# A change to a kernel

A Trainium2 kernel in Tile for eight cores. Each change is traced through the code before it is run; then its result is given, and at the end why.

## The inputs

From the reference program:

~~~python
kernel_name = 'mk_xattn_ffn_d1_seqx_r2_27e98e'
~~~

The reference program's inputs, by name, type and shape, before any split over the cores:

~~~text
x: bfloat16 [1, 4096, 512]
ctx_1024: bfloat16 [1, 3202, 512]
L0_xattn_Wq: bfloat16 [512, 512]
L0_xattn_bq: bfloat16 [512]
L0_xattn_Wk: bfloat16 [512, 512]
L0_xattn_bk: bfloat16 [512]
L0_xattn_Wv: bfloat16 [512, 512]
L0_xattn_bv: bfloat16 [512]
L0_xattn_Wo: bfloat16 [512, 512]
L0_xattn_bo: bfloat16 [512]
L0_ffn_W_experts: bfloat16 [8, 512, 512]
L0_ffn_b_experts: bfloat16 [8, 512]
L0_ffn_W_router: bfloat16 [8, 512]
L0_ffn_b_router: bfloat16 [8]
~~~

## The kernel

This version passes the check below. Parts that the changes do not touch are left out, as marked.

~~~python
import numpy as np
import concourse.bass as bass
from concourse import mybir
BF = mybir.dt.bfloat16
F32 = mybir.dt.float32
AF = mybir.ActivationFunctionType
OP = mybir.AluOpType
PSUM = bass.MemoryType.PSUM
D = 512
NK = 4
H = 16
E = 32
HG = 4
S = 3202
SH = 384
REP = S - 8 * SH
NX = REP - 128
SQ = SH // 2
NB = 4
SCALE = 1.0 / float(np.sqrt(E))
EPS = 1e-5
NEXP = 8
GROUP = 3
LAG = 2
FIRST = 6
NEAR = 1
PER = 4.7
TURNS = 37
START = 2.25
DENSE = 1500
FILL = 512
SAFE = 60.0
QMAX, KMAX = 19.0, 25.0
WARM = 9
def input_shard_spec():
    return {
        "x": (None, ("core_a", "core_b", "hbm"), None),
        "L0_ffn_W_experts": (("core_a", "core_b", "hbm"), None, None),
    }
def _consts():
    ident = np.eye(128, dtype=np.float32)
    m2 = np.zeros((128, HG, H), np.float32)
    for p in range(128):
        for g in range(HG):
            m2[p, g, 4 * g + p // 32] = 1.0
    c1 = np.concatenate([ident, m2.reshape(128, 64)], axis=1)
    vm = np.zeros((32, 512), np.float32)
    for r in range(32):
        vm[r, 32 * (r // 2):32 * (r // 2) + 32] = 1.0
    return c1, vm
def kernel(tc, ins, outs):
# ... lines 52 to 55 left out
    ET = mybir.EngineType
    AX = mybir.AxisListType.X
    c1_np, vm_np = _consts()
    with tc.tile_pool(name="cst", bufs=1) as cst, \
            tc.tile_pool(name="big", bufs=1) as big, \
            tc.tile_pool(name="pp", bufs=10) as pp, \
            tc.tile_pool(name="wk", bufs=2) as wk:
        xq = big.tile([128, 4, D], BF, name="xq")
# ... lines 64 to 66 left out
        c1f = cst.tile([128, 192], BF, name="c1f")
        nc.gpsimd.dma_start(out=c1f[:], in_=nc.inline_tensor(c1_np, name="c1tab")[:])
        ident = c1f[:, 0:128]
        xo = big.tile([128, 4, D], BF, name="xo")
# ... lines 71 to 73 left out
        xe = big.tile([NX, D], BF, name="xe")
        nc.scalar.dma_start(out=xe[:], in_=ctx[0, 8 * SH + 128:S, :])
        wk_t = cst.tile([128, NK, D], BF, name="wk_t")
        nc.sync.dma_start(out=wk_t[:], in_=ins["L0_xattn_Wk"].rearrange("(k p) o -> p k o", p=128))
        bk_r = cst.tile([1, D], BF, name="bk_r")
        nc.gpsimd.dma_start(out=bk_r[:], in_=ins["L0_xattn_bk"].rearrange("(a o) -> a o", a=1))
        bq16 = cst.tile([16, 4, E], BF, name="bq16")
        nc.gpsimd.dma_start(out=bq16[:], in_=ins["L0_xattn_bq"].rearrange("(h a e) -> h a e", a=1, e=E).to_broadcast([16, 4, E]))
        wk_own = cst.tile([128, NK, 2 * E], BF, name="wk_own")
        nc.sync.dma_start(out=wk_own[:], in_=ins["L0_xattn_Wk"].rearrange("(k p) o -> p k o", p=128)[:, :, bass.ds(pid * (2 * E), 2 * E)])
        bk_own = cst.tile([1, 2 * E], BF, name="bk_own")
        nc.sync.dma_start(out=bk_own[:], in_=ins["L0_xattn_bk"][bass.ds(pid * (2 * E), 2 * E)].rearrange("(a o) -> a o", a=1))
        wq_t = cst.tile([128, NK, D], BF, name="wq_t")
        nc.sync.dma_start(out=wq_t[:], in_=ins["L0_xattn_Wq"].rearrange("(k p) o -> p k o", p=128))
        rept = cst.tile([64, 2, 4, E], BF, name="rept")
        wv_t = cst.tile([128, NK, D], BF, name="wv_t")
        nc.sync.dma_start(out=wv_t[:], in_=ins["L0_xattn_Wv"].rearrange("(k p) o -> p k o", p=128))
        bvb = cst.tile([128, D], BF, name="bvb")
        nc.gpsimd.dma_start(out=bvb[:], in_=ins["L0_xattn_bv"].rearrange("(a o) -> a o", a=1).to_broadcast([128, D]))
        wv_own = cst.tile([128, NK, 2 * E], BF, name="wv_own")
        nc.sync.dma_start(out=wv_own[:], in_=ins["L0_xattn_Wv"].rearrange("(k p) o -> p k o", p=128)[:, :, bass.ds(pid * (2 * E), 2 * E)])
        bv_own = cst.tile([128, 2 * E], BF, name="bv_own")
        nc.sync.dma_start(out=bv_own[:], in_=ins["L0_xattn_bv"][bass.ds(pid * (2 * E), 2 * E)].rearrange("(a o) -> a o", a=1).to_broadcast([128, 2 * E]))
        vmask = cst.tile([32, D], BF, name="vmask")
        nc.gpsimd.dma_start(out=vmask[:], in_=nc.inline_tensor(vm_np, name="vmtab")[:])
        wraw = big.tile([128, NK, D], BF, name="wraw")
        xb = big.tile([128, NB, D], BF, name="xb")
        wo_t = cst.tile([128, NK, D], BF, name="wo_t")
        bo_r = cst.tile([1, D], BF, name="bo_r")
        wr = cst.tile([8, D], BF, name="wr")
        br_r = cst.tile([1, NEXP], BF, name="br_r")
        be_t = cst.tile([8, D], BF, name="be_t")
        def late_loads():
            for dst, corner, src in (
                (wraw[:], wraw[0:1, 0, 0:1], ins["L0_ffn_W_experts"][0].rearrange("(t p) i -> p t i", p=128)),
                (wr[:], wr[0:1, 0:1], ins["L0_ffn_W_router"][:, :]),
                (xb[:], xb[0:1, 0, 0:1], x[0].rearrange("(t p) d -> p t d", p=128)),
                (wo_t[:], wo_t[0:1, 0, 0:1], ins["L0_xattn_Wo"].rearrange("(k p) o -> p k o", p=128)),
                (bo_r[:], bo_r[0:1, 0:1], ins["L0_xattn_bo"].rearrange("(a o) -> a o", a=1)),
                (br_r[:], br_r[0:1, 0:1], ins["L0_ffn_b_router"].rearrange("(a o) -> a o", a=1)),
                (be_t[:], be_t[0:1, 0:1], ins["L0_ffn_b_experts"][:, :]),
            ):
                nc.vector.memset(corner, 0.0)
                nc.sync.dma_start(out=dst, in_=src)
        zw = cst.tile([128, 512], BF, name="zw")
        nc.vector.memset(zw[:], 0.0)
        neghalf = cst.tile([128, 4], F32, name="neghalf")
        nc.vector.memset(neghalf[:], -0.5)
        ones32 = cst.tile([128, 32], BF, name="ones32")
        nc.vector.memset(ones32[:], 1.0)
        ones_w = cst.tile([1, SH], BF, name="ones_w")
        nc.vector.memset(ones_w[:], 1.0)
        ones_r = ones_w[:, 0:128]
        limits = cst.tile([1, 2], F32, name="limits")
        nc.vector.memset(limits[:, 0:1], QMAX ** 2)
        nc.vector.memset(limits[:, 1:2], KMAX ** 2)
        KR = [big.tile([64, 8, SQ], BF, name=f"KR{h}") for h in range(2)]
        VA = [big.tile([128, 8, 3, E], BF, name=f"VA{h}") for h in range(2)]
        QR = [big.tile([128, 8, 4, 32], BF, name=f"QR{h}") for h in range(2)]
        WA = big.tile([128, 8, NK, D], BF, name="WA")
        YA = [nc.dram_tensor(f"ya{b}", [8, 128, D], BF) for b in range(NB - 1)]
        YA += [big.tile([128, 8, D // 2], BF, name=f"YA3{h}") for h in range(2)]
        k_own = [big.tile([64, 8, SQ], BF, name=f"k_own{h}") for h in range(2)]
        v_own = [big.tile([128, 3, 8 * E], BF, name=f"v_own{h}") for h in range(2)]
        VX = big.tile([128, 2 * E], BF, name="VX")
        VE = big.tile([32, 2 * E], BF, name="VE")
        q_own = [big.tile([128, 8, 128], BF, name=f"q_own{h}") for h in range(2)]
        wt_own = big.tile([128, NK, D], BF, name="wt_own")
        cT = big.tile([128, NK, SH + REP], BF, name="cT")
        KT = big.tile([128, 2, 25 * 128], BF, name="KT")
        kbd = big.tile([128, 2, HG, 32], BF, name="kbd")
        vbd = big.tile([32, 2, D], BF, name="vbd")
        pex = big.tile([32, NB, 128], BF, name="pex")
        cex = big.tile([128, NK, 32], BF, name="cex")
        xT = big.tile([128, NK, 4, 128], BF, name="xT")
        wrT = cst.tile([128, NK, NEXP], BF, name="wrT")
        bqf = cst.tile([128, H], F32, name="bqf")
# ... lines 151 to 153 left out
        blocks = cst.tile([128, 4, 32], BF, name="blocks")
        qm = cst.tile([128, 4, 32], BF, name="qm")
        ql_max = cst.tile([128, 1], F32, name="ql_max")
        QF = [big.tile([128, 8, 4, 32], BF, name=f"QF{h}") for h in range(2)]
        far = cst.tile([128, 4], BF, name="far")
        unsafe = cst.tile([1, 32], BF, name="unsafe")
        everyone = cst.tile([1, 8, 32], BF, name="everyone")
        redo = cst.tile([1, 1], mybir.dt.int32, name="redo")
        YX = nc.dram_tensor("yx", [8, 128, NB * D], BF)
# ... lines 163 to 166 left out
        ) as cc, tc.manual_schedule(engines={ET.PE, ET.Activation, ET.DVE}):
            def share(dst, src, sem, **pat):
                inc = cc.remote_dma_broadcast_einops(dst, src, remote_sem=cc.sems[sem], **pat)
                cc.wait_inc(cc.sems[sem], inc, acquire=[dst])
            def copy(eng, dst, src):
                if eng == 0:
                    nc.scalar.activation(dst, src, AF.Copy)
                else:
                    nc.vector.tensor_copy(dst, src)
            def k_pair(hh, c, kp):
                for k in range(NK + 1):
                    for u in range(4):
                        col = (2 * (c + u // 2) + hh) * E
                        nc.tensor.matmul(
                            kp[32 * u:32 * u + 32, :],
                            lhsT=wk_t[:, k, col:col + E] if k < NK else bk_r[:, col:col + E],
                            rhs=cT[:, k, (u % 2) * SQ:(u % 2 + 1) * SQ] if k < NK else ones_w[:, 0:SQ], start=(k == 0), stop=(k == NK))
            def k_own_copy(hh, c, kp, engs):
                for d in range(2):
                    copy(engs[d], k_own[hh][:, c + d:c + 4:2, :], kp[64 * d:64 * d + 64, :, :])
            def k_replicated(hh, alloc, eng):
# ... lines 188 to 195 left out
                kex = wk.tile([128, NX], BF, name="kex")
# ... lines 197 to 202 left out
            def v_replicated(alloc):
                vp = alloc([128, 2, 2 * E])
                kinds = ((VX, 128, cT[:, :, SH:SH + 128]), (VE, 32, cex[:]))
                for j, (dst, rows, src) in enumerate(kinds):
                    for k in range(NK):
                        nc.tensor.matmul(vp[0:rows, j, :], lhsT=src[:, k, :], rhs=wv_own[:, k, :], start=(k == 0), stop=(k == NK - 1))
                for j, (dst, rows, src) in enumerate(kinds):
                    nc.vector.tensor_tensor(dst[:], vp[0:rows, j, :], bv_own[0:rows, :], OP.add)
            def q_heads(hh, c0, n, alloc):
                qp = alloc([128, n, 128])
                for c in range(c0, c0 + n):
                    h = 2 * c + hh
                    for k in range(NK):
                        for i in range(4):
                            nc.tensor.matmul(qp[32 * i:32 * i + 32, c - c0, :], lhsT=wq_t[:, k, h * E:(h + 1) * E], rhs=xT[:, k, i, :], start=(k == 0), stop=(k == NK - 1))
                bias = bqf[:].rearrange("p (c h) -> p h c", h=2)[:, hh, c0:c0 + n]
                nc.vector.tensor_tensor(q_own[hh][:, c0:c0 + n, :], qp[:], bias.unsqueeze(2).to_broadcast([128, n, 128]), OP.add)
            def v_tile(hh, t, alloc):
                vp = alloc([128, 8 * E])
                for k in range(NK):
                    nc.tensor.matmul(
                        vp[:].rearrange("p (c e) -> p c e", e=E),
                        lhsT=cT[:, k, t * 128:(t + 1) * 128],
                        rhs=wv_t[:, k, :].rearrange("p (c h e) -> p h c e", h=2, e=E)[:, hh], start=(k == 0), stop=(k == NK - 1))
                nc.vector.tensor_tensor(
                    v_own[hh][:, t, :].rearrange("p (c e) -> p c e", e=E), vp[:].rearrange("p (c e) -> p c e", e=E),
                    bvb[:].rearrange("p (c h e) -> p h c e", h=2, e=E)[:, hh], OP.add)
            def share_k(hh):
                share(KR[hh][:], k_own[hh][:], 4 * hh, rearrange="R p S f -> S p R f")
            def share_q(hh):
                share(QR[hh][:].rearrange("p r g q -> p r (g q)"), q_own[hh][:], 4 * hh + 1, rearrange="R p S f -> S p R f")
            def share_v(hh):
                share(VA[hh][:], v_own[hh][:], 4 * hh + 2, rearrange="R p t (S f) -> S p R t f")
            def query(rows, b, g, src):
                return src[b // 2][rows, 4 * (b % 2):4 * (b % 2) + 4, g, :]
            def replicate(hh, r, alloc, eng):
                kp = alloc([128, SH])
                for u in range(2):
                    nc.tensor.matmul(kp[:, u * SQ:(u + 1) * SQ], lhsT=rept[:, u].rearrange("p i e -> p (i e)"), rhs=KR[hh][:, r, :], start=True, stop=True)
                copy(eng, KT[:, hh, r * SH:(r + 1) * SH], kp[:])
            def spread_v(hh):
                nc.vector.tensor_tensor(
                    vbd[:, hh].rearrange("p (j d) -> p j d", d=E),
                    VE[:, hh * E:(hh + 1) * E].unsqueeze(1).to_broadcast([32, H, E]),
                    vmask[:].rearrange("p (j d) -> p j d", d=E), OP.mult)
            def square_keys(hh, square):
                nc.gpsimd.memset(xsq, 0.0)
                square(ksq, KR[hh][:].rearrange("p r s -> p (r s)"))
                for n, rest in ((0, KT[0:32, hh, 8 * SH:8 * SH + 128]), (128, kbd[0:32, hh, 0, :])):
                    square(xsq[:, n:n + rest.shape[1]], rest)
            def square_pool(dst, src):
                nc.gpsimd.tensor_tensor(dst, src, src, OP.mult)
            def square_act(dst, src):
                nc.scalar.activation(dst, src, AF.Square)
            def square_queries(hh):
                square_pool(qsq, QR[hh][:].rearrange("p r g q -> p (r g q)"))
            head = c1f[:, 128:132]
            def far_keys(hh, t):
                for c in range(12):
                    nc.tensor.matmul(t[:, 2 * c:2 * c + 2], lhsT=ksq[:, c * 128:(c + 1) * 128], rhs=head[0:64, 0:2], start=True, stop=True)
                for c in range(2):
                    nc.tensor.matmul(t[:, 24 + c:25 + c], lhsT=xsq[:, c * 128:(c + 1) * 128], rhs=head[0:32, 0:1], start=True, stop=True)
                nc.vector.tensor_reduce(far[:, 2 * hh + 1:2 * hh + 2], t[:, 0:26], AX, OP.max)
            def far_queries(hh, t):
                for c in range(8):
                    nc.tensor.matmul(t[:, 4 * c:4 * c + 4], lhsT=qsq[:, c * 128:(c + 1) * 128], rhs=head, start=True, stop=True)
                nc.vector.tensor_reduce(far[:, 2 * hh:2 * hh + 1], t[:, 0:32], AX, OP.max)
            def farthest(col, n, t):
                for j in range(n):
                    nc.tensor.matmul(t[:, j, :], lhsT=far[:, col + j:col + j + 1], rhs=ident, start=True, stop=True)
                sq = wk.tile([1, 2], F32, name="sq")
                nc.vector.tensor_reduce(sq[:, 0:n], t[:, 0:n, :], AX, OP.max)
                return sq
            def set_queries(hh, okb, t):
                nc.tensor.matmul(t[:], lhsT=ones_r, rhs=okb[:], start=True, stop=True)
                okc = wk.tile([128, 1], F32, name="okc")
                nc.vector.tensor_copy(okc[:], t[:])
                nc.vector.tensor_scalar(QF[hh][:], QR[hh][:], okc[:], None, OP.mult)
            def bound_test(hh, t):
                sq = farthest(2 * hh, 2, t)
                ok = wk.tile([1, 4], F32, name="ok")
                nc.vector.tensor_tensor(ok[:, 0:2], sq[:], limits[:], OP.is_le)
                nc.vector.tensor_tensor(ok[:, 2:3], sq[:, 0:1], sq[:, 1:2], OP.mult)
                nc.vector.scalar_tensor_tensor(ok[:, 3:4], ok[:, 2:3], (SAFE / SCALE) ** 2, ok[:, 0:1], OP.is_le, OP.mult)
                okb = wk.tile([1, 1], BF, name="okb")
                nc.vector.tensor_tensor(okb[:], ok[:, 3:4], ok[:, 1:2], OP.mult)
                nc.vector.tensor_scalar(unsafe[:, hh:hh + 1], okb[:], -1.0, 1.0, OP.mult, OP.add)
                return okb
            with tc.tile_pool(name="ps0", bufs=1, space=PSUM) as ps0:
                spots = [0]
                def alloc0(shape, dt=F32):
                    spots[0] += 1
                    return ps0.tile(shape, dt, name=f"ps{(spots[0] - 1) % 6}")
                scr = wk.tile([128, 1], F32, name="scr")
                nc.scalar.activation(scr[:], neghalf[:, 0:1], AF.Exp)
                wps = ps0.tile([128, 512], F32, name="kpa1")
                for i in range(WARM):
                    nc.tensor.matmul(wps[:], lhsT=zw[:, 0:128], rhs=zw[:], start=True, stop=True)
                def transpose_rows(src, rows, dst, eng):
                    tp = alloc0([128, NK, 128], BF)
                    for k in range(NK):
                        nc.tensor.transpose(tp[:, k, 0:rows], src[:, k * 128:(k + 1) * 128], ident[0:rows, 0:rows])
                    copy(eng, dst, tp[:, :, 0:rows])
                st4 = wk.tile([128, 4, 6], F32, name="st4", bufs=1)
# ... lines 307 to 315 left out
                mv4 = wk.tile([128, 4, 2], F32, name="mv4", bufs=1)
                for i in range(4):
                    nc.vector.bn_aggr(mv4[:, i, :], st4[:, i, :])
                ve4 = wk.tile([128, 4], F32, name="ve4", bufs=1)
                nc.vector.tensor_scalar(ve4[:], mv4[:, :, 1], EPS, None, OP.add)
                rs4 = wk.tile([128, 4], F32, name="rs4", bufs=1)
# ... lines 322 to 327 left out
                kpa = [ps0.tile([128, 2, SQ], F32, name=f"kpa{h}", bufs=1) for h in range(2)]
# ... lines 329 to 347 left out
                for r in range(8):
                    if r == 3:
                        far_keys(0, ps0.tile([128, 64], F32, name="kpa0"))
                    if r == 5:
                        sq = farthest(1, 1, ps0.tile([1, 2, 128], F32, name="kpa1"))
                    replicate(0, r, lambda shape: ps0.tile(shape, F32, name=spot[r]), int(r in (1, 3)))
                okk = wk.tile([1, 1], BF, name="okk", bufs=1)
                nc.vector.tensor_tensor(okk[:], sq[:, 0:1], limits[:, 1:2], OP.is_le)
                kpm = ps0.tile([128, 1], F32, name="kpa0")
                nc.tensor.matmul(kpm[:], lhsT=ones_r, rhs=okk[:], start=True, stop=True)
                first = query(slice(0, 128), 0, 0, QR)
                fsq = wk.tile([128, 4, 32], BF, name="fsq", bufs=1)
                nc.vector.tensor_tensor(fsq[:], first, first, OP.mult)
                ql = ps0.tile([128, 128], F32, name="ps2")
# ... lines 362 to 364 left out
                v_tile(0, 0, lambda shape: ps0.tile(shape, F32, name="ps5"))
            with tc.tile_pool(name="psr", bufs=1, space=PSUM, reuse_waits="tile") as psr:
                def misc(shape, dt=F32):
                    if state["last bank"]:
                        return state["last bank"](shape, dt)
                    return psr.tile(shape, dt, name=f"bank{(state['pair'] + 1) % 2}")
                quartets = []
                for b in range(NB):
                    for pair in range(2):
# ... lines 374 to 376 left out
                        if pair == 0:
                            quartets.append((b, None, None))
                units = [(m, i) for m in range(len(quartets)) for i in range(4)]
                groups = [units[k:k + GROUP] for k in range(0, len(units), GROUP)]
                acc = {}
                state = {"pair": -1, "last": -1, "n": -1, "open": False, "last bank": None, "busy": -9, "hold": -1}
                miscq = []
                def later(delay, fn, length=1, wait=0, light=False):
                    miscq.append((delay, fn, length, state["n"] + wait, light))
                def value(kt, hh):
                    return VA[hh][:, kt // 3, kt % 3, :] if kt < 24 else VX[:, hh * E:(hh + 1) * E]
                def part(m, c):
                    b, pair, pay = quartets[m]
                    if pair is None:
                        return 24, c
                    return 4 * pay[1] + c, 2 * pair + pay[0]
                def emit_extra(hh):
                    t = misc([32, 2, 128])
                    for bb in range(2):
                        for g in range(HG):
                            nc.tensor.matmul(t[:, bb, :], lhsT=kbd[:, hh, g, :], rhs=query(slice(0, 128), 2 * hh + bb, g, QF), start=(bb == 0 and g == 0), stop=(g == HG - 1), skip_group_check=True)
                    nc.scalar.activation(pex[:, 2 * hh:2 * hh + 2, :], t[:], AF.Exp, scale=SCALE)
                def emit_scores(n, us, idle):
                    s = psr.tile([128, GROUP, 512], F32, name="s", bufs=2)
# ... lines 401 to 410 left out
                    p = pp.tile([128, GROUP, 512], BF, name="p")
                    k = len(us)
                    nc.scalar.activation(p[:, 0:k, :], s[:, 0:k, :], AF.Exp, scale=SCALE)
                    ph = pp.tile([128, GROUP, 256], BF, name="ph", bufs=9)
# ... lines 415 to 418 left out
                def start_pair(b, pair):
                    while state["open"]:
                        miscq.pop(0)[1]()
                    state["pair"] += 1
                    a = psr.tile([128, 2, 2, 128], F32, name=f"bank{state['pair'] % 2}")
                    acc[(b, pair)] = a
                    for gl in range(2):
                        g = 2 * pair + gl
                        nc.tensor.matmul(a[:, 0, gl, :], lhsT=vbd[:, b // 2, g * 128:(g + 1) * 128], rhs=pex[:, b, :], start=(gl == 0), stop=False, skip_group_check=True)
                        nc.tensor.matmul(a[:, 1, gl, :], lhsT=vmask[:, g * 128:(g + 1) * 128], rhs=pex[:, b, :], start=False, stop=False, skip_group_check=True)
                def emit_pv(m, pair, part_of=None):
                    b = quartets[m][0]
                    a = acc[(b, pair)]
                    whole = quartets[m][1] is None
                    for which in ([part_of] if whole else [0]):
                        for c in (range(2 * pair, 2 * pair + 2) if whole else range(2 * part_of, 2 * part_of + 2)):
                            kt, g = part(m, c)
                            for i in range(4):
                                p, _, j = where[(m, i)]
                                nc.tensor.matmul(a[32 * i:32 * i + 32, which, g - 2 * pair, :], lhsT=ones32[:] if which else value(kt, b // 2), rhs=p[:, j, c * 128:(c + 1) * 128], start=False, stop=False, skip_group_check=True)
                def emit_sum(m, c):
                    b, pair, pay = quartets[m]
                    a = acc[(b, pair)]
                    if True:
                        for i in range(4):
                            _, ph, j = where[(m, i)]
                            nc.tensor.matmul(a[32 * i:32 * i + 32, 1, pay[0], :], lhsT=ones32[:], rhs=ph[:, j, c * 128:(c + 1) * 128], start=False, stop=(pay == (1, 5) and c == 1), skip_group_check=True)
                attnT = {}
                def finish_pair(b, pair, now=False):
                    a = acc.pop((b, pair))
                    if pair == 0:
                        attnT[b] = wk.tile([128, HG, 128], BF, name="attnT")
                    rc = wk.tile([128, 2, 128], F32, name="rc", bufs=1)
                    if now:
                        src = a
                    else:
                        src = wk.tile([128, 2, 2, 128], F32, name="ac", bufs=1)
                        nc.vector.tensor_copy(src[:], a[:])
                    def divide(gl):
                        nc.vector.reciprocal(rc[:, gl, :], src[:, 1, gl, :])
                        nc.vector.tensor_tensor(attnT[b][:, 2 * pair + gl, :], src[:, 0, gl, :], rc[:, gl, :], OP.mult)
# ... lines 460 to 465 left out
                def wo_matmuls(b, o, ks, last):
                    for k in ks:
                        nc.tensor.matmul(o, lhsT=attnT[b][:, k, :], rhs=wo_t[:, k, :], start=(k == 0), stop=(k == last))
                def gate_logits(x2, t):
                    for k in range(NK):
                        nc.tensor.matmul(t[:], lhsT=x2[:, k, :], rhs=wrT[:, k, :], start=(k == 0), stop=False)
                    nc.tensor.matmul(t[:], lhsT=ones_r, rhs=br_r[:], start=False, stop=True)
                    lg = wk.tile([128, NEXP], F32, name="lg")
                    nc.vector.tensor_copy(lg[:], t[:])
                    m8 = wk.tile([128, 8], F32, name="m8")
                    nc.vector.max(m8[:], lg[:])
                    nm = wk.tile([128, 1], F32, name="nm")
                    nc.vector.tensor_scalar(nm[:], m8[:, 0:1], -1.0, None, OP.mult)
                    return lg, m8, nm
                def gate_weights(lg, m8, nm):
                    ex = wk.tile([128, NEXP], F32, name="ex")
                    sm = wk.tile([128, 1], F32, name="sm")
                    nc.scalar.activation(ex[:], lg[:], AF.Exp, bias=nm[:], accum_out=sm[:])
                    rsm = wk.tile([128, 1], F32, name="rsm")
                    nc.vector.reciprocal(rsm[:], sm[:])
                    wm = wk.tile([128, NEXP], F32, name="wm")
                    nc.vector.scalar_tensor_tensor(wm[:], lg[:], m8[:, 1:2], ex[:], OP.is_ge, OP.mult)
                    w = wk.tile([128, NEXP], F32, name="w")
                    nc.vector.tensor_scalar(w[:], wm[:], rsm[:], None, OP.mult)
                    wb = wk.tile([128, NEXP], BF, name="wbb")
                    nc.vector.tensor_copy(wb[:], w[:])
                    return w, wb
                def transposed(xn, t):
                    for k in range(NK):
                        nc.tensor.transpose(t[:, k, :], xn[:, k * 128:(k + 1) * 128], ident)
                    x2 = wk.tile([128, NK, 128], BF, name="x2")
                    nc.vector.tensor_copy(x2[:], t[:])
                    return x2
                def transposed_weights(wb, t):
                    nc.tensor.transpose(t[:], wb[:], ident)
                    wT = wk.tile([8, 128], BF, name="wT")
                    nc.vector.tensor_copy(wT[:], t[:])
                    return wT
                sel = wq_t[0:8, 2:4, :].rearrange("p a (b q) -> p (a b) q", q=128)
                turn = [0]
                def spread_weights(wT, e0, t):
                    for j in range(4):
                        nc.tensor.matmul(t[:, j, :], lhsT=sel[:, e0 + j, :], rhs=wT[:], start=True, stop=True)
                def scaled_rows(x2, wB):
                    t = wk_t[:, turn[0] % 4, :].rearrange("p (k q) -> p k q", k=NK)
                    turn[0] += 1
                    nc.vector.tensor_tensor(t, x2[:], wB.unsqueeze(1).to_broadcast([128, NK, 128]), OP.mult)
                    return t
                def layernorm(src, dst):
                    st = wk.tile([128, 6], F32, name="st")
                    nc.vector.bn_stats(st[:], src)
                    mv = wk.tile([128, 2], F32, name="mv")
                    nc.vector.bn_aggr(mv[:], st[:])
                    ve = wk.tile([128, 1], F32, name="ve")
                    nc.vector.tensor_scalar(ve[:], mv[:, 1:2], EPS, None, OP.add)
                    rs = wk.tile([128, 1], F32, name="rs")
                    nc.gpsimd.tensor_tensor(rs[:], ve[:], neghalf[:, 0:1], OP.pow)
                    return lambda: nc.vector.tensor_scalar(dst, src, mv[:, 0:1], rs[:], OP.subtract, OP.mult)
                def bound_all():
                    nc.vector.tensor_reduce(redo[:], everyone[:].rearrange("p r f -> p (r f)"), AX, OP.max)
                def ffn_stages(b):
                    st = {}
                    def wo(ks):
                        def f():
# ... lines 530 to 534 left out
                            state["open"] = ks[-1] < NK - 1
                            if not state["open"]:
                                state["busy"] = state["n"]
                                st["x1"] = wk.tile([128, D], F32, name="x1")
                                nc.vector.tensor_tensor(st["x1"][:], st["o"][:], xb[:, b, :], OP.add)
                                st["xn"] = wk.tile([128, D], BF, name="xn")
                                spread.append((False, layernorm(st["x1"][:], st["xn"][:])))
                        return f
                    def tr():
                        st["x2"] = transposed(st["xn"], misc([128, NK, 128], BF))
                    def logits():
                        st["lg"] = gate_logits(st["x2"], misc([128, NEXP]))
                    def gate():
                        st["w"], st["wb"] = gate_weights(*st["lg"])
                    def wtr():
                        st["wT"] = transposed_weights(st["wb"], misc([8, 128], BF))
                    def moe(e, ks):
                        def f():
                            if ks[0] == 0:
                                if e == 0:
                                    gate()
                                st["z"] = misc([128, D])
                            for k in ks:
                                nc.tensor.matmul(st["z"][:], lhsT=st["x2"][:, k, :], rhs=WA[:, e, k, :], start=(k == 0), stop=(k == NK - 1))
                            state["open"] = ks[-1] < NK - 1
                            if not state["open"]:
                                nc.vector.scalar_tensor_tensor(st["x1"][:], st["z"][:], st["w"][:, e:e + 1], st["x1"][:], OP.mult, OP.add)
                        return f
                    def bias():
                        t = misc([128, D])
                        nc.tensor.matmul(t[:], lhsT=st["wT"][:], rhs=be_t[:], start=True, stop=True)
                        yb = wk.tile([128, D], BF, name="yb")
                        nc.vector.tensor_tensor(yb[:], t[:], st["x1"][:], OP.add)
                        share(YA[b][:], yb[:], 7 + b, repeat="R p f -> S R p f")
                        nc.sync.dma_start(out=out[0].rearrange("(r t p) d -> t r p d", r=8, p=128)[b], in_=YA[b][:])
                    later(1, wo([0, 1]), 2, wait=4)
                    later(0, wo([2, 3]))
                    later(3, tr, light=True)
                    later(2, logits, light=True)
                    for e in range(NEXP):
                        later(1, moe(e, [0, 1]), 2)
                        later(0, moe(e, [2, 3]))
                        if e == 1:
                            later(1, wtr, light=True)
                    later(1, bias, light=True)
                    if b == 2:
                        later(1, bound_all)
                        nc.gpsimd.tensor_copy(sel, ident[0:8, 0:8].unsqueeze(2).to_broadcast([8, NEXP, 128]))
                def w_tr(k):
                    def f():
                        t = misc([128, NK, 128], BF)
                        for o in range(4):
                            nc.tensor.transpose(t[:, o, :], wraw[:, o, k * 128:(k + 1) * 128], ident)
                        nc.vector.tensor_copy(wt_own[:, k, :], t[:].rearrange("p o c -> p (o c)"))
                        if k == NK - 1:
                            share(WA[:], wt_own[:], 3, repeat="R p k o -> S p R k o")
                    return f
                def wr_tr():
                    t = misc([128, NK, NEXP], BF)
                    for k in range(NK):
                        nc.tensor.transpose(t[:, k, :], wr[:, k * 128:(k + 1) * 128], ident[0:8, 0:8])
                    nc.vector.tensor_copy(wrT[:], t[:])
                def v_first(t):
                    v_tile(0, t, misc)
                    if t == 2:
                        share_v(0)
                ok = {}
                def other(shape):
                    return psr.tile(shape, F32, name="bank1")
                def test(hh, alloc):
                    ok[hh] = bound_test(hh, alloc([1, 2, 128]))
                    if hh:
                        share(everyone[:], unsafe[:], 8 + NB, repeat="R p f -> S p R f")
                later(1, lambda: v_first(1))
                later(1, lambda: far_queries(0, other([128, 64])))
                later(1, lambda: v_first(2))
                later(0, lambda: test(0, other))
                later(1, lambda: v_replicated(misc))
                later(0, lambda: set_queries(0, ok[0], other([128, 1])))
                for k in range(NK):
                    later(1 if k else 4, w_tr(k))
                later(1, wr_tr, light=True)
                def k_late(c):
                    kp = misc([128, 1, SQ])
                    k_pair(1, c, kp[:, 0, :])
                    for d in range(2):
                        copy(1, k_own[1][:, c + d, :], kp[64 * d:64 * d + 64, 0, :])
                    if c == 6:
                        share_k(1)
                def q_late(c):
                    q_heads(1, c, 2, misc)
                    if c == 6:
                        share_q(1)
                def v_late(t):
                    v_tile(1, t, misc)
                    if t == 2:
                        share_v(1)
                for c in range(0, 8, 2):
                    later(1, lambda c=c: k_late(c))
                for c in range(0, 8, 2):
                    later(1, lambda c=c: q_late(c))
                for t in range(3):
                    later(1, lambda t=t: v_late(t))
                later(1, lambda: k_replicated(1, misc, 1))
                def replicate_late(r):
                    return lambda: replicate(1, r, misc, 1)
                later(2, lambda: (replicate_late(0)(), square_keys(1, square_pool), square_queries(1)), light=True)
                for r in range(1, 4):
                    later(1, replicate_late(r), light=True)
                later(1, lambda: far_keys(1, misc([128, 64])), light=True)
                later(1, replicate_late(4), light=True)
                later(1, lambda: far_queries(1, misc([128, 64])), light=True)
                later(1, replicate_late(5), light=True)
                later(1, lambda: test(1, misc), light=True)
                later(1, replicate_late(6), light=True)
                later(1, lambda: set_queries(1, ok[1], misc([128, 1])), light=True)
                later(1, replicate_late(7), light=True)
                later(1, lambda: (spread_v(1), emit_extra(1)), light=True)
                tail = []
                sums = []
                switch = []
                for m in range(len(quartets)):
                    b, pair, pay = quartets[m]
                    ready = (4 * m + 3) // GROUP
                    if pay == (0, 0):
                        tail += sums
                        sums = []
                        if m:
                            tail.append((0, 0, lambda b=b - (pair == 0), pair=pair: end_pair(b, 1 - pair)))
                        switch.append(ready + LAG if m else FIRST)
                        tail.append((switch[-1], START, lambda b=b, pair=pair: start_pair(b, pair)))
                        if pair:
                            tail += [(0, 2, lambda m=m - 1, h=h: emit_pv(m, 1, h)) for h in range(2)]
                    tail += [(ready + LAG, 2, lambda m=m, pair=pair, h=h: emit_pv(m, pair or 0, h)) for h in range(2)]
                    if pair is not None:
                        sums += [(ready + LAG + 1, 1, lambda m=m, c=c: emit_sum(m, c)) for c in range(2)]
                        if len(sums) > 4:
                            tail += sums[:2]
                            sums = sums[2:]
                tail += sums
                def end_pair(b, pair):
                    finish_pair(b, pair)
                    state["hold"] = state["n"]
                    if pair == 1:
                        ffn_stages(b)
                def drain(n, most=9):
                    cost = 0
                    while tail and cost < most and tail[0][0] <= n:
                        _, c, fn = tail.pop(0)
                        fn()
                        cost += c
                    return cost
                def pace(n, queue):
                    if n < TURNS or sum(c for r, c, _ in queue if r <= n) >= 27:
                        return 8
                    return 0 if n % 2 else 10
                def until_switch(n):
                    i = 0
                    for later_n in range(n + 1, len(groups)):
                        most, cost = pace(later_n, tail[i:]), 0
                        while i < len(tail) and cost < most and tail[i][0] <= later_n:
                            if tail[i][1] == START:
                                return later_n - n
                            cost += tail[i][1]
                            i += 1
                    return 99
                def run_misc(n):
                    if not miscq or n <= state["hold"]:
                        return 0
                    delay, fn, length, first, light = miscq[0]
                    if n >= TURNS and length == 2:
                        length = 1
                    if n < max(state["last"] + delay, first) or until_switch(n) <= length + NEAR:
                        return 0
                    miscq.pop(0)
                    fn()
                    state["last"] = n
                    return 2 if light else 1
                square_queries(0)
                fold = None
                ran = cost = 0
                past = []
                for n, us in enumerate(groups):
                    state["n"] = n
                    past.append(384 + int(128 * cost) + (0, 1024, 150, 2048)[ran])
                    spare = 2 * DENSE - sum(past[-2:])
                    spare = max(0, min(spare // 64 * 64, 768 if n > FIRST else 512 * (n > 0)))
                    past[-1] += spare
                    nxt = emit_scores(n, us, spare)
                    if fold:
                        fold(nc.gpsimd if spread and spread[0][0] or state["busy"] == n - 1 else nc.vector)
                    fold = nxt
                    if n == FIRST - 2:
                        emit_extra(0)
                        state["hold"] = n + 1
                    if n == FIRST - 1:
                        spread_v(0)
                    if spread:
                        spread.pop(0)[1]()
                    turns = n >= TURNS
                    cost = drain(n, pace(n, tail))
                    ran = 0
                    if cost == 0 or cost <= 6 and not turns or miscq and miscq[0][4]:
                        ran = run_misc(n)
                        if ran and cost == 0 and miscq and miscq[0][0] == 0 and run_misc(n):
                            ran = 3
                fold(nc.vector)
                while tail:
                    drain(len(groups) + LAG + 9)
                finish_pair(NB - 1, 1, now=True)
                while spread or len(miscq) > 8 or 0 < len(miscq) <= 2 or state["open"]:
                    (spread if spread else miscq).pop(0)[1]()
            with tc.tile_pool(name="pst", bufs=1, space=PSUM, reuse_waits="tile") as pst:
                def bank(n, shape, dt=F32):
                    return pst.tile(shape, dt, name=f"t{n}")
                def fill(n):
                    for _ in range(n):
                        nc.tensor.matmul(warm[:], lhsT=zw[:, 0:128], rhs=zw[:], start=True, stop=True)
                spare_banks = [0]
                def spare_bank(shape, dt):
                    spare_banks[0] += 1
                    return bank(4 + spare_banks[0] % 3, shape, dt)
                state["last bank"] = spare_bank
                def more(n):
                    for _ in range(n):
                        if len(miscq) > 2:
                            miscq.pop(0)[1]()
                        else:
                            fill(2)
                b = NB - 1
                HD = D // 2
                warm = bank(3, [128, 512])
                o = bank(0, [128, D])
                nc.tensor.matmul(o[:], lhsT=ones_r, rhs=bo_r[:], start=True, stop=False)
                nc.tensor.matmul(o[:], lhsT=ident, rhs=xb[:, b, :], start=False, stop=False)
                for k in range(NK):
                    if k == 2:
                        more(2)
                    if k == 3:
                        fill(1)
                    nc.tensor.matmul(o[:], lhsT=attnT[b][:, k, :], rhs=wo_t[:, k, :], start=False, stop=(k == NK - 1))
                xn = wk.tile([128, D], BF, name="xn")
                apply = layernorm(o[:], xn[:])
                more(2)
                apply()
                x1 = wk.tile([128, D], F32, name="x1")
                nc.vector.tensor_copy(x1[:], o[:])
                more(2)
                x2 = transposed(xn, bank(1, [128, NK, 128], BF))
                fill(2)
                lg = gate_logits(x2, bank(2, [128, NEXP]))
                yb = [wk.tile([128, HD], BF, name=f"ybh{h}", bufs=1) for h in range(2)]
                HALF = NEXP // 2
                z = [bank(n, [128, D]) for n in (3, 4, 5, 6)]
                def expert(e):
                    for k in range(NK):
                        nc.tensor.matmul(z[e][:], lhsT=x2[:, k, :], rhs=WA[:, e, k, :], start=(k == 0), stop=(k == NK - 1))
                def add(e):
                    nc.vector.scalar_tensor_tensor(x1[:], z[e][:], w[:, e:e + 1], x1[:], OP.mult, OP.add)
                expert(0)
                expert(1)
                w, wb = gate_weights(*lg)
                while miscq:
                    miscq.pop(0)[1]()
                add(0)
                wT = transposed_weights(wb, bank(2, [8, 128], BF))
                expert(2)
                add(1)
                wB = bank(7, [128, HALF, 128])
                spread_weights(wT, HALF, wB)
                expert(3)
                xw = []
                for e in range(HALF):
                    xw.append(scaled_rows(x2, wB[:, e, :]))
                add(2)
                add(3)
                for h in range(2):
                    cols = slice(h * HD, (h + 1) * HD)
                    t = bank(h, [128, HD])
                    nc.tensor.matmul(t[:], lhsT=wT[:], rhs=be_t[:, cols], start=True, stop=False)
                    for e in range(HALF):
                        for k in range(NK):
                            nc.tensor.matmul(t[:], lhsT=xw[e][:, k, :], rhs=WA[:, HALF + e, k, cols], start=False, stop=(e == HALF - 1 and k == NK - 1))
                    nc.vector.tensor_tensor(yb[h][:], t[:], x1[:, cols], OP.add)
                    share(YA[b + h][:], yb[h][:], 7 + b + h, repeat="R p f -> S p R f")
                    (nc.scalar if h else nc.sync).dma_start(out=out[0].rearrange("(r t p) d -> t p r d", r=8, p=128)[b][:, :, h * HD:(h + 1) * HD], in_=YA[b + h][:])
            again = nc.values_load(redo[:], min_val=0, max_val=1, skip_runtime_bounds_check_because="the largest of comparisons, 0 or 1")
            with tc.If(again >= 1, preferred_fallthrough_block=False), tc.tile_pool(name="pse", bufs=1, space=PSUM) as pse:
                exact = wraw[:].rearrange("p b (g q) -> p b g q", g=HG)
                chunks = [(512 * c, min(512, 8 * SH + 128 - 512 * c)) for c in range(7)]
                def spot(name, shape, dt=F32):
                    return pse.tile(shape, dt, name=name)
                def scores(hh, c, qc, i):
                    rows = slice(32 * i, 32 * i + 32)
                    off, w = chunks[c]
                    extra = NX if c == 6 else 0
                    t = spot("sc", [128, 512])
                    nc.tensor.matmul(t[:, 0:w], lhsT=qc[rows, :], rhs=KT[rows, hh, off:off + w], start=True, stop=True)
                    if extra:
                        nc.tensor.matmul(t[:, w:w + NX], lhsT=qc[rows, :], rhs=kbd[rows, hh, 0, NX * i:NX * i + NX], start=True, stop=True)
                    return t[:, 0:w + extra], w + extra
                pe = xq[:, 2, :]
                pt = xq[:, 3, :].rearrange("p (j q) -> p j q", j=4)
                for b in range(NB):
                    hh = b // 2
                    with tc.For_i(0, HG, 1) as g:
                        qc = wk.tile([128, 128], BF, name="qc", bufs=1)
                        nc.vector.tensor_copy(
                            qc[:].rearrange("p (r a q) -> p r a q", r=4, a=1), QR[hh][:, 4 * (b % 2):4 * (b % 2) + 4, bass.ds(g, 1), :])
                        ob = wk.tile([128, 4, E], BF, name="ob", bufs=1)
                        for i in range(4):
                            mx = wk.tile([128, 7], F32, name="emx", bufs=1)
                            sm = wk.tile([128, 8], F32, name="esm", bufs=1)
                            for c in range(7):
                                v, _ = scores(hh, c, qc, i)
                                nc.vector.tensor_reduce(mx[:, c:c + 1], v, AX, OP.max)
                            nc.vector.tensor_reduce(sm[:, 7:8], mx[:], AX, OP.max)
                            nc.vector.tensor_scalar(sm[:, 7:8], sm[:, 7:8], -SCALE, None, OP.mult)
                            o = spot("pv", [128, E])
                            for c in range(7):
                                v, w = scores(hh, c, qc, i)
                                nc.scalar.activation(pe[:, 0:w], v, AF.Exp, scale=SCALE, bias=sm[:, 7:8], accum_out=sm[:, c:c + 1])
                                tp = spot("tp", [128, 4, 128], BF)
                                for j in range((w + 127) // 128):
                                    n = min(128, w - 128 * j)
                                    kt = 4 * c + j
                                    nc.tensor.transpose(tp[0:n, j, :], pe[:, 128 * j:128 * j + n], ident)
                                    nc.vector.tensor_copy(pt[0:n, j, :], tp[0:n, j, :])
                                    nc.tensor.matmul(
                                        o[:], lhsT=pt[0:n, j, :], rhs=value(kt, hh) if kt < 25 else VE[0:NX, hh * E:hh * E + E],
                                        start=(kt == 0), stop=(kt == 25))
                            nc.vector.tensor_reduce(sm[:, 7:8], sm[:, 0:7], AX, OP.add)
                            nc.vector.reciprocal(sm[:, 7:8], sm[:, 7:8])
                            nc.vector.tensor_scalar(ob[:, i, :], o[:], sm[:, 7:8], None, OP.mult)
                        tp = spot("tp", [128, 4, 128], BF)
                        nc.tensor.transpose(tp[:, 0, :], ob[:].rearrange("p i e -> p (i e)"), ident)
                        nc.vector.tensor_copy(exact[:, b, bass.ds(g, 1), :], tp[:, 0:1, :])
                    o = spot("big", [128, D])
                    nc.tensor.matmul(o[:], lhsT=ones_r, rhs=bo_r[:], start=True, stop=False)
                    for k in range(NK):
                        nc.tensor.matmul(o[:], lhsT=exact[:, b, k, :], rhs=wo_t[:, k, :], start=False, stop=(k == NK - 1))
                    x1 = wk.tile([128, D], F32, name="x1")
                    nc.vector.tensor_tensor(x1[:], o[:], xb[:, b, :], OP.add)
                    xn = wk.tile([128, D], BF, name="xn")
                    layernorm(x1[:], xn[:])()
                    x2 = transposed(xn, spot("tr", [128, NK, 128], BF))
                    w, wb = gate_weights(*gate_logits(x2, spot("small", [128, NEXP])))
                    wT = transposed_weights(wb, spot("small2", [8, 128], BF))
                    for e in range(NEXP + 1):
                        z = spot("big", [128, D])
                        if e < NEXP:
                            for k in range(NK):
                                nc.tensor.matmul(z[:], lhsT=x2[:, k, :], rhs=WA[:, e, k, :], start=(k == 0), stop=(k == NK - 1))
                            nc.vector.scalar_tensor_tensor(x1[:], z[:], w[:, e:e + 1], x1[:], OP.mult, OP.add)
                        else:
                            nc.tensor.matmul(z[:], lhsT=wT[:], rhs=be_t[:], start=True, stop=True)
                            nc.vector.tensor_tensor(wt_own[:, b, :], z[:], x1[:], OP.add)
                share(YX[:], wt_own[:].rearrange("p b d -> p (b d)"), 9 + NB, repeat="R p f -> S R p f")
                for b in range(NB):
                    nc.sync.dma_start(out=out[0].rearrange("(r t p) d -> t r p d", r=8, p=128)[b], in_=YX[:, :, b * D:(b + 1) * D])
~~~

## The check

Each version is built for the chip and then run in the instruction-level simulator with its race detector on. The run must end, and the outputs must be finite and agree with the reference within bounds. A version can fail by a data race, a semaphore race, a deadlock, NaN or inf, wrong values, a read of memory that it has not written, or a refusal by the build. The simulator fills memory that was never written with NaN and refuses most reads of bytes that still belong to an earlier tile. Tile gives a tile its slot at its first write; tiles of one tag take their slots in the order in which the code first writes them, while other ready work may be reordered; a deadlock over slots is found when the kernel is built. The race detector takes semaphore waits and drains, with what follows from them, as order. Queue order serves between TensorE's matmuls and transposes, except in the row-tile case below; on another engine it does not order a compute instruction's write after an earlier compute instruction's read, whatever the distance. It also counts as data races, when nothing orders them, two engines on one PSUM bank and 32-partition quadrant, reads included; two matmuls from different row tiles of one tiling mode into one bank and quadrant; and two Pool instructions in which different Q7 cores both read or both write the same 16 partitions, the cores being counted from each operand's start partition. A wait on an engine's compute instruction covers its earlier compute instructions. Most reads of SBUF or PSUM bytes last written under another tensor's name are refused, padding included.

## Change 1, to the kernel above

~~~diff
--- before.py
+++ after.py
@@ -734,7 +734,7 @@
                     turns = n >= TURNS
                     cost = drain(n, pace(n, tail))
                     ran = 0
-                    if cost == 0 or cost <= 6 and not turns or miscq and miscq[0][4]:
+                    if cost == 0 or cost <= 6 and not turns or cost < 10 and miscq and miscq[0][4]:
                         ran = run_misc(n)
                         if ran and cost == 0 and miscq and miscq[0][0] == 0 and run_misc(n):
                             ran = 3
~~~

### Trace

1. The diff has one hunk, in the group loop. The last clause of the gate on `run_misc(n)` changes from `miscq and miscq[0][4]` to `cost < 10 and miscq and miscq[0][4]`. No tile, semaphore or shape is edited. What moves is the turn on which light entries of `miscq` leave, and so what remains in the queue after the loop.

2. When can `cost` reach 10? With `pace` 8, the last addition starts below 8, so the ceiling is 9.25. Only even turns from `TURNS = 37` onward use 10, so earlier turns are unchanged. Lines 374-376 are left out; `kt < 24`, `4 * pay[1] + c` and `pay == (1, 5)` give 12 quartets per pair plus one None quartet. That makes 100 quartets, 400 units, and n = 0..133.

3. `drain` by hand, with gate `(4m+3)//3 + 2`, P costing 4 and S costing 2.
 - n=36: S24, end_pair, START, P25 = 8.25; `ffn_stages(0)` is queued.
 - n=38: 4. n=40: 10. n=42: 8. n=44: 10. n=46: 8. n=48: 10. n=50: 8. n=52: 10.
 - Odd turns cost 0, because the ready sum never reaches 27.
 - START falls at 54, 70, 88, 104 and 120. `until_switch(n) <= length + NEAR` blocks the two turns before each, and `hold` blocks the turn itself.

4. Is the second-half preparation late? Before 37, `replicate_late(2)` runs at 33. After that: rep3 37, far_keys 38, rep4 39, (40 skipped) far_queries 41, rep5 42, test 43, (44 skipped) rep6 45, set_queries 46, rep7 47, (48 skipped) emit_extra 49. Scores of block 2 start with unit 200, in group 66. `QF[1]`, `KT[:, 1]` and `pex` are written well before then, so no unwritten read arises here.

5. The FFN queue. Heavy entries need `cost == 0`, hence odd turns, and a delay-0 second half goes with its first.
 - ffn(0): wo 51, tr 55, logits 57, moe0 59, moe1 61, wtr 62 (cost 8), moe2..4 63, 65, 67, moe5..7 71, 73, 75. bias is skipped at 76 (cost 10) and runs at 77.
 - ffn(1): wo 79, tr 82 (cost 8), logits skipped at 84, run at 85, moe0 89, moe1 91, wtr skipped at 92, run at 93, moe2..5 95..101, moe6 105, moe7 107, bias skipped at 108, run at 109.
 - ffn(2), queued at 104: wo 111, tr 114 (cost 8), logits skipped at 116, run at 117, moe0 121, moe1 123, wtr skipped at 124, run at 125, moe2..5 127, 129, 131, 133.

6. After n=133, six entries remain: moe6 twice, moe7 twice, bias, bound_all. The old gate gives emit_extra 46, ffn(1) bias 98, ffn(2) wo 109 and moe7 133, leaving two entries. Those two satisfy `0 < len(miscq) <= 2` and are popped inside `psr`. Six satisfies neither that nor `len(miscq) > 8`, and `state["open"]` is False after moe5's second half. The six therefore pass into `pst`.

7. Which banks do they get? `state["last bank"] = spare_bank` hands out `4 + spare_banks[0] % 3`.
 - The first `more(2)` pops both halves of moe6: count 1, tag t5.
 - The second `more(2)` pops moe7: count 2, tag t6.
 - The third only fills, because `len(miscq) > 2` is false.
 - bias and bound_all wait for `while miscq:`. There bias calls `misc([128, D])`: count 3, `4 + 0`, tag t4.

8. Is t4 free at that point? `z = [bank(n, [128, D]) for n in (3, 4, 5, 6)]` makes `z[1]` a t4 tile, and `expert(1)` writes it before `while miscq`. The pool has `bufs=1`. The only reader of `z[1]` is `add(1)`, which comes after the loop. The bias matmul on TensorE therefore waits for `add(1)` on VectorE to release the slot.

9. Can `add(1)` run first? `tc.manual_schedule(engines={ET.PE, ET.Activation, ET.DVE})` still encloses this code, so VectorE keeps written order. `nc.vector.tensor_tensor(yb[:], t[:], st["x1"][:], OP.add)` precedes `add(0)` and `add(1)`, and it reads the bias matmul's output. The Trainium skill describes the VectorE queue as strict FIFO, so `add(1)` cannot pass it. The cycle is: bias matmul waits for `add(1)`, `add(1)` stands behind yb, yb waits for the bias matmul.

10. Would other leftovers have escaped? Eight entries put moe5, 6, 7 on t5, t6, t4 and bias on t5, which `expert(2)` writes only later. Four put bias on t6. Six is the bad count.

11. Left-out lines of emit_scores, ffn_stages and finish_pair are not guessed at; the counts use only the printed queue entries. The one fault found is the slot cycle on t4, fixed by the written order rather than by timing. The build is expected to report a deadlock before any value is computed.

Verdict before the run: it deadlocks (chance of passing: 5 in 100).

### Result

The version deadlocked.

~~~text
concourse.bass_interp.DeadlockException: Deadlock detected!
Tile t4_6381 (needed by I-6382, InstMatmult from kernel.py::565) is waiting for a slot of tag 't4' (without tag= or offset=, a tile's tag is its name) of pool 'pst' (bufs=1); all of that tag's slots are held by t4_6359.
If the tiles on a line above must be live at the same time, raise bufs= for their tag or give some of them another tag.
Core 0, ins I-6384, InstTensorTensor from kernel.py::567 deadlocked waiting for instruction I-6382, InstMatmult from kernel.py::565 to complete in instruction I-6384
Core 0, ins I-6385, InstRemoteDMABroadcastHostgenTriggerAnt from kernel.py::169 deadlocked waiting for instruction I-6384, InstTensorTensor from kernel.py::567 to complete in instruction I-6385
Core 0, ins I-6386, InstRemoteWaitInc from kernel.py::170 deadlocked waiting for instruction I-6385, InstRemoteDMABroadcastHostgenTriggerAnt from kernel.py::169 to complete in instruction I-6386
Core 0, ins I-6387, InstDMACopy from kernel.py::569 deadlocked waiting for instruction I-6386, InstRemoteWaitInc from kernel.py::170 to complete in instruction I-6387
Core 0, ins I-6387, InstDMACopy from kernel.py::569 deadlocked waiting for instruction I-6385, InstRemoteDMABroadcastHostgenTriggerAnt from kernel.py::169 to complete in instruction I-6387
Core 0, ins I-6388, InstTensorReduce from kernel.py::525 deadlocked waiting for instruction I-6384, InstTensorTensor from kernel.py::567 to start in instruction I-6388
Core 0, ins I-6389, InstTensorScalarPtr from kernel.py::793 deadlocked waiting for instruction I-6388, InstTensorReduce from kernel.py::525 to start in instruction I-6389
Core 0, ins I-6391, InstMatmult from kernel.py::500 deadlocked waiting for instruction I-6382, InstMatmult from kernel.py::565 to start in instruction I-6391
Core 0, ins I-6393, InstTensorCopy from kernel.py::502 deadlocked waiting for instruction I-6391, InstMatmult from kernel.py::500 to complete in instruction I-6393
[cut]
~~~

## Trying a fix

Steps 7 to 9 found this fault. In the message, `t4_6359` is `z[1]`, `t4_6381` the bias tile; I-6382 is its matmul, I-6384 the yb add ahead of `add(1)`. Spare tiles need tags first written after `while miscq:`: t5, t6 and t7.

~~~diff
--- before.py
+++ after.py
@@ -754,5 +754,5 @@
                 def spare_bank(shape, dt):
                     spare_banks[0] += 1
-                    return bank(4 + spare_banks[0] % 3, shape, dt)
+                    return bank(5 + spare_banks[0] % 3, shape, dt)
                 state["last bank"] = spare_bank
                 def more(n):
~~~

With six entries left, moe6 takes t6, moe7 t7 and bias t5. `expert(2)`, `expert(3)` and `wB` reach those tags only after `while miscq:`, and the readers of the spare tiles stand earlier on VectorE, so no cycle remains. Every tag still fits one 2 KiB bank, eight in all. Two slots hold block 2's and block 3's `x1`. The remaining risk is a second fault in the longer leftover queue that the deadlock hid. Chance of passing: 88 in 100.

The patched version passed the check.

The run confirms that with spare tiles on t5 to t7 the build orders every instruction and the check passes; it was not run on a chip. The patch cures the fault and keeps the whole gate change. It gives up a free t7: `wB` now waits for the reader of moe7's tile, a wait that VectorE's written order already meets. Leftover counts other than six were not run with the patch. The try's word "need" is stricter than the fault asks: a spare tile may also take a tag already written, if the readers of its holder stand earlier on their engine. For bias that holds for t1, whose holder is read by the copy in `transposed`.

## Why change 1 failed

The rule, from the message and the code: with `bufs=1`, the last reader of a tag's holder must not stand, in manual order on its engine, behind an instruction that needs the tag's next tile. By the count in step 6, before the change two entries remained and were popped inside `psr`, so bias drew no tile in `pst` and the overlap of spare tags with `z[1]` did no harm.

On a chip. The build stops while the instructions are being ordered, so no program exists and nothing reaches a chip.

The trace in hindsight. The forecast was right, and by the true cause. Steps 5 to 9 decided it: the turn count leaving six entries, then count 3 giving t4, then the VectorE order. The result settles the leftover doubt: the bias matmul asked for t4, and `bound_all`'s reduce stands behind the yb add. Step 2 inferred the quartet count across left-out lines, and the ffn turns rest on that count. Step 10's outcomes for four and eight entries are not run. The patched version passes with the change's gate in place, which agrees with a fault in the spare tags and not in the gate alone.

To carry over. When a change shifts how many queued closures survive a loop, count the survivors against every exit condition, then walk the one-slot tags they will draw later. For each, check that the holder's last reader does not stand behind the new user in manual order.
